# GpSimd scatter and gather loops of the MoE dispatch: a small Pool memset after each indirect DMA, into a new SBUF tensor

A Trainium2 kernel in raw Bass, reviewed for correctness before it was run.

## The reference

~~~python
import numpy as np
import jax
import jax.numpy as jnp
def _softmax(x, axis=-1):
    return jax.nn.softmax(x, axis=axis)
def _gelu(x):
    return jax.nn.gelu(x, approximate=True)
def _silu(x):
    return jax.nn.silu(x)
def _sigmoid(x):
    return jax.nn.sigmoid(x)
def _layernorm(x, axis=-1, eps=1e-05):
    m = jnp.mean(x, axis=axis, keepdims=True)
    v = jnp.var(x, axis=axis, keepdims=True)
    return (x - m) / jnp.sqrt(v + eps)
def _scatter_add(tgt, idx, src, axis=0):
    return tgt.at[idx].add(src)
def _segment_sum(src, seg, n):
    return jax.ops.segment_sum(src, seg, n)
kernel_name = 'mk_hybrid_d1_jaxref_r8_9e6b59'
def setup_inputs(seed: int=0):
    np.random.seed(seed)
    _w = jnp.asarray
    def _L0_attn_a_setup():
        import jax, jax.numpy as jnp
        import numpy as np
        NUM_HEADS = 16
        ROPE_BASE = 10000.0
        QK_GAIN_INIT = 12.0
        EPS = 1e-06
        ROPE_MASK = jnp.asarray(np.tile([1.0, 0.0], NUM_HEADS // 2), dtype=jnp.float32)
        def _rope_cos_sin(seqlen, head_dim, dtype):
            half = head_dim // 2
            inv_freq = ROPE_BASE ** (-jnp.arange(0, half, dtype=jnp.float32) / half)
            theta = jnp.arange(seqlen, dtype=jnp.float32)[:, None] * inv_freq[None, :]
            return (jnp.cos(theta).astype(dtype), jnp.sin(theta).astype(dtype))
        def _apply_rope(t, cos, sin):
            d2 = t.shape[-1] // 2
            t1, t2 = (t[..., :d2], t[..., d2:])
            c = cos[None, :, None, :]
            s = sin[None, :, None, :]
            return jnp.concatenate([t1 * c - t2 * s, t1 * s + t2 * c], axis=-1)
        def _unit_norm(t):
            return t * jax.lax.rsqrt(jnp.sum(t * t, axis=-1, keepdims=True) + EPS)
        key = jax.random.key(seed)
        k0, k1, k2 = jax.random.split(key, 3)
        B, S, Dm = (2, 256, 256)
        x = jax.random.normal(k0, (B, S, Dm), dtype=jnp.float32)
        w_qkv = jax.random.normal(k1, (Dm, 3 * Dm), dtype=jnp.float32) * Dm ** (-0.5)
        w_out = jax.random.normal(k2, (Dm, Dm), dtype=jnp.float32) * Dm ** (-0.5)
        q_gain = jnp.full((NUM_HEADS,), QK_GAIN_INIT, dtype=jnp.float32)
        return {'x': x, 'w_qkv': w_qkv, 'w_out': w_out, 'q_gain': q_gain}
    _L0_attn_a_in = _L0_attn_a_setup()
    def _L0_attn_b_setup():
        import jax, jax.numpy as jnp
        import numpy as np
        B, SQ, H = (2, 256, 256)
        NH = 16
        HN = H // NH
        key = jax.random.key(seed)
        ks = jax.random.split(key, 6)
        query = jax.random.normal(ks[0], (B, SQ, H), dtype=jnp.float32)
        k_in = jax.random.normal(ks[1], (B, SQ, H), dtype=jnp.float32)
        v_in = jax.random.normal(ks[2], (B, SQ, H), dtype=jnp.float32)
        Wqkv = jax.random.normal(ks[3], (3 * H, H), dtype=jnp.float32) * (1.0 / np.sqrt(H))
        Wproj = jax.random.normal(ks[4], (H, H), dtype=jnp.float32) * (1.0 / np.sqrt(H))
        bproj = jnp.zeros((H,), dtype=jnp.float32)
        return {'query': query, 'key': k_in, 'value': v_in, 'Wqkv': Wqkv, 'Wproj': Wproj, 'bproj': bproj}
    _L0_attn_b_in = _L0_attn_b_setup()
    def _L0_ffn_setup():
        import jax, jax.numpy as jnp
        import numpy as np
        B, T, D = (2, 128, 256)
        E, F, K = (64, 64, 4)
        S, HS = (2, 64 * 4)
        key = jax.random.key(seed)
        ks = jax.random.split(key, 9)
        s = 0.02
        f32 = jnp.float32
        return {'x': jax.random.normal(ks[0], (B, T, D), f32), 'router_w': jax.random.normal(ks[1], (D, E), f32) * s, 'router_bias': jnp.zeros((E,), f32), 'wg': jax.random.normal(ks[2], (E, D, F), f32) * s, 'wu': jax.random.normal(ks[3], (E, D, F), f32) * s, 'wd': jax.random.normal(ks[4], (E, F, D), f32) * s, 'swg': jax.random.normal(ks[5], (S, D, HS), f32) * s, 'swu': jax.random.normal(ks[6], (S, D, HS), f32) * s, 'swd': jax.random.normal(ks[7], (S, HS, D), f32) * s}
    _L0_ffn_in = _L0_ffn_setup()
    _d = {'L0_attn_a_x': _L0_attn_a_in['x'], 'L0_attn_a_w_qkv': _L0_attn_a_in['w_qkv'], 'L0_attn_a_w_out': _L0_attn_a_in['w_out'], 'L0_attn_a_q_gain': _L0_attn_a_in['q_gain'], 'L0_attn_b_key': _L0_attn_b_in['key'], 'L0_attn_b_value': _L0_attn_b_in['value'], 'L0_attn_b_Wqkv': _L0_attn_b_in['Wqkv'], 'L0_attn_b_Wproj': _L0_attn_b_in['Wproj'], 'L0_attn_b_bproj': _L0_attn_b_in['bproj'], 'L0_ffn_router_w': _L0_ffn_in['router_w'], 'L0_ffn_router_bias': _L0_ffn_in['router_bias'], 'L0_ffn_wg': _L0_ffn_in['wg'], 'L0_ffn_wu': _L0_ffn_in['wu'], 'L0_ffn_wd': _L0_ffn_in['wd'], 'L0_ffn_swg': _L0_ffn_in['swg'], 'L0_ffn_swu': _L0_ffn_in['swu'], 'L0_ffn_swd': _L0_ffn_in['swd']}
    _x0 = _d['L0_attn_a_x']
    _d['L0_attn_a_x'] = jax.random.normal(jax.random.fold_in(jax.random.key(seed), 1), (8, 256, 256), dtype=_x0.dtype)
    del _x0
    return _d
def reference(L0_attn_a_x, L0_attn_a_w_qkv, L0_attn_a_w_out, L0_attn_a_q_gain, L0_attn_b_key, L0_attn_b_value, L0_attn_b_Wqkv, L0_attn_b_Wproj, L0_attn_b_bproj, L0_ffn_router_w, L0_ffn_router_bias, L0_ffn_wg, L0_ffn_wu, L0_ffn_wd, L0_ffn_swg, L0_ffn_swu, L0_ffn_swd):
    def _L0_attn_a_ref(x, w_qkv, w_out, q_gain):
        import jax, jax.numpy as jnp
        import numpy as np
        NUM_HEADS = 16
        ROPE_BASE = 10000.0
        QK_GAIN_INIT = 12.0
        EPS = 1e-06
        ROPE_MASK = jnp.asarray(np.tile([1.0, 0.0], NUM_HEADS // 2), dtype=jnp.float32)
        def _rope_cos_sin(seqlen, head_dim, dtype):
            half = head_dim // 2
            inv_freq = ROPE_BASE ** (-jnp.arange(0, half, dtype=jnp.float32) / half)
            theta = jnp.arange(seqlen, dtype=jnp.float32)[:, None] * inv_freq[None, :]
            return (jnp.cos(theta).astype(dtype), jnp.sin(theta).astype(dtype))
        def _apply_rope(t, cos, sin):
            d2 = t.shape[-1] // 2
            t1, t2 = (t[..., :d2], t[..., d2:])
            c = cos[None, :, None, :]
            s = sin[None, :, None, :]
            return jnp.concatenate([t1 * c - t2 * s, t1 * s + t2 * c], axis=-1)
        def _unit_norm(t):
            return t * jax.lax.rsqrt(jnp.sum(t * t, axis=-1, keepdims=True) + EPS)
        B, S, Dm = x.shape
        H = NUM_HEADS
        D = Dm // H
        qkv = (x @ w_qkv).reshape(B, S, 3, H, D)
        q, k, v = (qkv[:, :, 0], qkv[:, :, 1], qkv[:, :, 2])
        q = _unit_norm(q)
        k = _unit_norm(k)
        cos, sin = _rope_cos_sin(S, D, x.dtype)
        m = ROPE_MASK[None, None, :, None]
        q = m * _apply_rope(q, cos, sin) + (1.0 - m) * q
        k = m * _apply_rope(k, cos, sin) + (1.0 - m) * k
        logits = jnp.einsum('bshd,bthd->bhst', q, k) * q_gain[None, :, None, None]
        causal = jnp.tril(jnp.ones((S, S), dtype=bool))
        logits = jnp.where(causal[None, None], logits, jnp.finfo(logits.dtype).min)
        attn = jax.nn.softmax(logits, axis=-1)
        y = jnp.einsum('bhst,bthd->bshd', attn, v).reshape(B, S, Dm)
        return y @ w_out
    def _L0_attn_b_ref(query, key, value, Wqkv, Wproj, bproj):
        import jax, jax.numpy as jnp
        import numpy as np
        B, SQ, H = (2, 256, 256)
        NH = 16
        HN = H // NH
        b, sq, h = query.shape
        nh, hn = (NH, HN)
        norm = 1.0 / jnp.sqrt(jnp.asarray(hn, query.dtype))
        x = jnp.transpose(query, (1, 0, 2)).reshape(sq * b, h)
        mixed = x @ Wqkv.T
        mixed = mixed.reshape(sq, b, nh, 3, hn)
        q = mixed[..., 0, :]
        k = mixed[..., 1, :]
        v = mixed[..., 2, :]
        q = q.reshape(sq, b * nh, hn).transpose(1, 0, 2)
        k = k.reshape(sq, b * nh, hn).transpose(1, 0, 2)
        v = v.reshape(sq, b * nh, hn).transpose(1, 0, 2)
        attn = jnp.einsum('gqd,gkd->gqk', q, k) * norm
        attn = jax.nn.softmax(attn, axis=-1)
        ctx = jnp.einsum('gqk,gkd->gqd', attn, v)
        ctx = ctx.reshape(nh, b, sq, hn)
        ctx = jnp.transpose(ctx, (2, 1, 0, 3)).reshape(sq * b, h)
        out = ctx @ Wproj.T + bproj
        out = out.reshape(sq, b, h)
        return jnp.transpose(out, (1, 0, 2))
    def _L0_ffn_ref(x, router_w, router_bias, wg, wu, wd, swg, swu, swd):
        import jax, jax.numpy as jnp
        import numpy as np
        B, T, D = (2, 128, 256)
        E, F, K = (64, 64, 4)
        S, HS = (2, 64 * 4)
        b, t, d = x.shape
        flat = x.reshape(b * t, d)
        n = flat.shape[0]
        logits = flat @ router_w
        scores = jax.nn.softmax(logits, axis=-1)
        _, topk_idx = jax.lax.top_k(logits + router_bias, K)
        topk_scores = jnp.take_along_axis(scores, topk_idx, axis=-1)
        topk_scores = topk_scores / topk_scores.sum(axis=-1, keepdims=True)
        comb = jnp.zeros((n, E), dtype=flat.dtype).at[jnp.arange(n)[:, None], topk_idx].set(topk_scores)
        g = jax.nn.silu(jnp.einsum('nd,edf->nef', flat, wg))
        u = jnp.einsum('nd,edf->nef', flat, wu)
        routed = jnp.einsum('ne,nef,efd->nd', comb, g * u, wd)
        sg = jax.nn.silu(jnp.einsum('nd,sdh->nsh', flat, swg))
        su = jnp.einsum('nd,sdh->nsh', flat, swu)
        shared = jnp.einsum('nsh,shd->nd', sg * su, swd)
        return (routed + shared).reshape(b, t, d)
    x = L0_attn_a_x
    x = x + _L0_attn_a_ref(_layernorm(x, axis=-1), L0_attn_a_w_qkv, L0_attn_a_w_out, L0_attn_a_q_gain)
    x = x + _L0_ffn_ref(_layernorm(x, axis=-1), L0_ffn_router_w, L0_ffn_router_bias, L0_ffn_wg, L0_ffn_wu, L0_ffn_wd, L0_ffn_swg, L0_ffn_swu, L0_ffn_swd)
    x = x + _L0_attn_b_ref(_layernorm(x, axis=-1), L0_attn_b_key, L0_attn_b_value, L0_attn_b_Wqkv, L0_attn_b_Wproj, L0_attn_b_bproj)
    x = x + _L0_ffn_ref(_layernorm(x, axis=-1), L0_ffn_router_w, L0_ffn_router_bias, L0_ffn_wg, L0_ffn_wu, L0_ffn_wd, L0_ffn_swg, L0_ffn_swu, L0_ffn_swd)
    return x
_drawn_inputs = setup_inputs
def setup_inputs(seed=0):
    import zlib
    import numpy as np
    out = dict(_drawn_inputs(seed))
    spreads = {'L0_attn_a_q_gain': (12.0, 0.2),
     'L0_attn_b_bproj': (0.0, 0.1),
     'L0_ffn_router_bias': (0.0, 0.8)}
    factors = {'L0_ffn_router_w': 8.0, 'L0_ffn_wg': 7.804, 'L0_ffn_wu': 7.742, 'L0_ffn_wd': 7.718}
    for name, (base, spread) in spreads.items():
        noise = np.random.default_rng([zlib.crc32(name.encode()), seed]).standard_normal(out[name].shape)
        drawn = base * np.exp(spread * noise) if base else spread * noise
        out[name] = jnp.asarray(drawn.astype(out[name].dtype))
    for name, factor in factors.items():
        out[name] = (out[name] * factor).astype(out[name].dtype)
    return out
~~~

## The kernel before

This version passed the check below.

Parts that the change does not touch are left out, as marked.

~~~python
from contextlib import ExitStack
import numpy as np
import concourse.bass as bass
from concourse import mybir
F32 = mybir.dt.float32
BF16 = mybir.dt.bfloat16
I32 = mybir.dt.int32
U32 = mybir.dt.uint32
ALU = mybir.AluOpType
ACT = mybir.ActivationFunctionType
AX = mybir.AxisListType
P = 128
B, S, D = 8, 256, 256
NT = B * S // P
TB = S // P
GT = 4
GROUPS = NT // GT
KC = D // P
H, HD = 16, 16
VW = 32
E, FF, K = 64, 64, 4
SH = 512
SC = SH // P
TERMS = [(0, 0), (0, 1), (1, 0), (1, 1), (0, 2), (2, 0)]
KR = len(TERMS) * HD
KM = KR + 24
NTILE = B * S * K // P + E
SLOTS = NTILE * P
EPS_LN, EPS_UNIT = 1e-5, 1e-6
GRING = 2 * TB * K
PAIRS = NTILE // 2
FIXED = PAIRS // 2
RING, XRING, YRING, FRING, GROUP = 4, 8, 4, 20, 4
FSLOTS, FGROUPS = FRING // GROUP, FIXED // GROUP
EMPTY = E + 128 * E
EARLY = 6
# ... lines 37 to 53 left out
def build(nc, t):
    with ExitStack() as ctx:
        def sb(name, shape, dt=F32):
            return ctx.enter_context(nc.sbuf_tensor(name, shape, dt))
        def signal(name, per_run=0):
            return Signal(ctx.enter_context(nc.semaphore(name)), per_run)
        X = sb("X", [P, NT, D])
# ... lines 61 to 73 left out
        ident = sb("ident", [P, P])
        cb = sb("cb", [P, 5 * P], BF16)
        identb, mask_s, mask_t, ltri, onesb = (cb[:, i * P:(i + 1) * P] for i in range(5))
        hot = sb("hot", [P, H])
        mparts = sb("mparts", [P, 2, TB, 24], BF16)
        negmax = sb("negmax", [P, 2, S], BF16)
        rotm = sb("rotm", [P, P])
        headsum = sb("headsum", [P, 32])
        tables = sb("tables", [P, 1024])
        headsel = tables[:, 0:512].rearrange("p (c n) -> p c n", c=2 * KC)
        cs = tables[:, 512:1024].rearrange("p (a n) -> p a n", a=2)
        gain = sb("gain", [P, KC])
        weights = [sb(f"weights{r}", [P, 2048]) for r in range(2)]
        wqk = [w[:, 0:1024].rearrange("p (c n) -> p c n", c=KC) for w in weights]
        wv = [w[:, 1024:1536].rearrange("p (c n) -> p c n", c=KC) for w in weights]
        wo = [w[:, 1536:2048].rearrange("p (c n) -> p c n", c=KC) for w in weights]
        bproj = sb("bproj", [P, D])
        rw = sb("rw", [P, KC, E])
        rb = sb("rb", [P, E])
        iot = sb("iot", [P, E])
        iotb = sb("iotb", [P, E], BF16)
        jcol = sb("jcol", [P, 1])
        swg = sb("swg", [P, KC, SH])
        swu = sb("swu", [P, KC, SH])
        swd = sb("swd", [P, SC, D])
        oh = sb("oh", [P, NT, K, E], BF16)
        comb = sb("comb", [P, NT, K])
        slot = sb("slot", [P, NT, K], I32)
        te = sb("te", [1, P // 2], I32)
        big = sb("big", [P, 2 * NT * D])
        v_all = big[:, 0:NT * D].rearrange("p (i h d) -> p i h d", i=NT, h=H)
        xn_all = big[:, 0:NT * D].rearrange("p (i d) -> p i d", i=NT)
        xnt_all = big[:, NT * D:].rearrange("p (c n) -> p c n", c=KC)
        y_all = big[:, NT * D:].rearrange("p (i d) -> p i d", i=NT)
        arena = sb("arena", [P, 12288])
        qs = [arena[:, 4096 * i:4096 * i + 2048].bitcast(BF16).rearrange("p (h n) -> p h n", h=H) for i in range(3)]
        ks = [arena[:, 4096 * i + 2048:4096 * i + 4096].bitcast(BF16).rearrange("p (h n) -> p h n", h=H) for i in range(3)]
        cload = arena[:, 0:5 * P]
        gu_slot = [arena[:, 2048 * i:2048 * i + 2048] for i in range(4)] + [weights[0][:, :]]
        down_slot = [arena[:, 8192 + 1024 * i:9216 + 1024 * i] for i in range(4)] + [tables[:, :]]
        fixed_gu = [gu_slot[i // GROUP][:, 512 * (i % GROUP):512 * (i % GROUP) + 512].rearrange("p (t n) -> p t n", t=2) for i in range(FRING)]
        fixed_d = [down_slot[i // GROUP][:, 256 * (i % GROUP):256 * (i % GROUP) + 256] for i in range(FRING)]
        spill = sb("spill", [P, 3072])
        over_gu = [spill[:, 512 * i:512 * i + 512].rearrange("p (t n) -> p t n", t=2) for i in range(RING)]
        over_d = [spill[:, 2048 + 256 * i:2304 + 256 * i] for i in range(RING)]
        xpair = [big[:, 512 * i:512 * i + 512].rearrange("p (t d) -> p t d", t=2) for i in range(XRING)]
        gring = [spill[:, D * i:D * (i + 1)] for i in range(12)] + [tables[:, D * i:D * (i + 1)] for i in range(GRING - 12)]
        tmp = sb("tmp", [P, 8800])
        qr = [tmp[:, 0:1024], tmp[:, 1024:2048]]
        sq = tmp[:, 2048:3072]
        nrm = tmp[:, 3072:3328]
        rinv = tmp[:, 3328:3584]
        qf = [tmp[:, 3584:4608], tmp[:, 4608:5632]]
        res = tmp[:, 5632:6656]
        rt = tmp[:, 6656:7168]
        pt = [at.bitcast(BF16).rearrange("p (s n) -> p s n", s=3) for at in (arena[:, 8192:9728], tmp[:, 7168:8704])]
        prob = [tmp[:, 512 * i:512 * i + 512] for i in range(8)]
        vb = [tmp[:, 4096 + 1024 * i:5120 + 1024 * i].rearrange("p (t h w) -> p t h w", t=TB, h=H) for i in range(3)]
        ot = [tmp[:, 7168 + 256 * i:7424 + 256 * i] for i in range(2)]
        yrow = tmp[:, 7680:8192]
        yt = tmp[:, 8192:8704]
        ytb = [arena[:, 1024 + 512 * i:1536 + 512 * i] for i in range(2)]
        mx = tmp[:, 8704:8736].rearrange("p (t h) -> p t h", h=H)
        hide = sb("hide", [P, 2 * P], BF16)
        masked = sb("masked", [P, 2, 3 * P], BF16)
        rs = tmp[:, 8752:8760]
        rem = tmp[:, 8760:8776]
        nmx = [sb(f"nmx{i}", [P, GT])[:, :] for i in range(2)]
        place_prod = spill[:, 0:1024]
        lb = spill[:, 0:256]
        pairk = spill[:, 256:512].bitcast(BF16).rearrange("p (a n) -> p a n", a=GT)
        slotmap = spill[:, 1024:1280].rearrange("p (i e) -> p i e", i=GT)
        far = spill[:, 1280:1536].rearrange("p (i e) -> p i e", i=GT)
        old_at, new_at, moved, grown, limit = (spill[:, 1536 + 64 * k:1600 + 64 * k] for k in range(5))
        tiles = [spill[:, 1856:1920], spill[:, 1920:1984]]
        cmp = spill[:, 1984:2048]
        ends = [spill[:, 2048:2112], spill[:, 2112:2176]]
        msk = [spill[:, 2176 + 128 * i:2304 + 128 * i].bitcast(BF16) for i in range(2)]
        msum = spill[:, 2432:2496].bitcast(BF16)
        cum = [spill[:, 2496:2528].bitcast(BF16), spill[:, 2528:2560].bitcast(BF16)]
        cumh = spill[:, 2560:2592].bitcast(BF16)
        m8 = spill[:, 2592:2624]
        i8 = spill[:, 2624:2656].bitcast(U32)
        idxb = spill[:, 2656:2664].bitcast(BF16)
        slotf = spill[:, 2664:2680]
        owner = spill[:, 2680:2684]
        tef = spill[:, 2684:2685]
        cnt_i = spill[:, 2688:2752].bitcast(I32)
        ntf = spill[:, 2752:2816]
        one64 = spill[:, 2816:2880]
        duo = sb("duo", [1, P])[:, :]
        scored = sb("scored", [P, NT * E + TB * K * E + 16])
        ex = scored[:, 0:NT * E].rearrange("p (i e) -> p i e", i=NT)
        prod = scored[:, NT * E:NT * E + TB * K * E]
        gk, gs, gr = (scored[:, NT * E + TB * K * E + a:NT * E + TB * K * E + b] for a, b in ((0, 8), (8, 10), (10, 12)))
        sth = [tmp[:, at:at + 512] for at in (2560, 3968)]
        sg = [[tmp[:, at:at + 512].rearrange("p (c n) -> p c n", c=2) for at in pair] for pair in ((4480, 8192), (7168, 7680))]
        late_th = [tmp[:, 2048 + 512 * i:2560 + 512 * i] for i in range(2)]
        late_g = [tmp[:, 3584 + 1024 * i:4608 + 1024 * i].rearrange("p (c n) -> p c n", c=SC) for i in range(2)]
        ypair = [tmp[:, 512 * i:512 * i + 512].rearrange("p (t d) -> p t d", t=2) for i in range(YRING)]
        xdt = [tmp[:, 5120 + 512 * i:5632 + 512 * i].rearrange("p (c n) -> p c n", c=KC) for i in range(4)]
        eh = [tmp[:, 2048 + 128 * i:2176 + 128 * i] for i in range(4)]
        eth = [tmp[:, 3456 + 128 * i:3584 + 128 * i] for i in range(2)]
        eg = [tmp[:, 3712 + 128 * i:3840 + 128 * i] for i in range(2)]
        zero = sb("zero", [P, D])
        ps = [ctx.enter_context(nc.psum_tensor(f"ps{i}", [P, 512], F32)) for i in range(8)]
        cload_in, heads_in = signal("cload_in"), signal("heads_in")
        consts_in, later_in, x_in = signal("consts_in"), signal("later_in"), [signal(f"x_in{q}") for q in range(4)]
        cast_done, setup_done = signal("cast_done"), signal("setup_done")
        phase_end = signal("phase_end")
        stat_done = signal("stat_done")
        ve_ready, rstd_ready = signal("ve_ready", 4 + B), signal("rstd_ready", 4 + B)
        xn_ready, xT_done, xt_ready = signal("xn_ready", 16), signal("xT_done", 8), signal("xt_ready", 8)
        qk_done, qk_raw = signal("qk_done", 16), signal("qk_raw", 16)
        v_done, v_out = signal("v_done", 8), signal("v_out", 8)
        sq_ready, ss_done, nrm_ready = signal("sq_ready"), signal("ss_done"), signal("nrm_ready")
        rinv_ready, spread_done, qn_ready, rot_done = signal("rinv_ready"), signal("spread_done"), signal("qn_ready"), signal("rot_done")
        rope_ready, qf_ready = signal("rope_ready"), signal("qf_ready")
        p1_ready, res_ready, p2_ready, p3_ready = (signal(n, 8) for n in ("p1_ready", "res_ready", "p2_ready", "p3_ready"))
        parts_stored = [signal(f"parts_stored{i}", 16 * 8 * B // 2) for i in range(2)]
        stack_in = [signal(f"stack_in{i}", 16 * len(TERMS) * 2 * (3 if i < 2 else 2)) for i in range(3)]
        vb_ready, vpad = signal("vb_ready", 8), signal("vpad", 1)
        s1_done, mx_ready, mT_done = signal("s1_done", 128), signal("mx_ready", 128), signal("mT_done", 16)
        hi_ready, rem_ready, mid_ready, lo_ready = (signal(n, 16) for n in ("hi_ready", "rem_ready", "mid_ready", "lo_ready"))
        hide_ready = signal("hide_ready")
        neg_out, neg_spread = signal("neg_out", 16), signal("neg_spread", 16)
        hot_ready = signal("hot_ready", 33)
        s2_done, exp_ready, pv_done = signal("s2_done", 128), signal("exp_ready", 128), signal("pv_done", 32)
        ot_ready, oT_done, rs_ready, y_ready = (signal(n, 32) for n in ("ot_ready", "oT_done", "rs_ready", "y_ready"))
        yT_done, yt_ready, op_done, x_added = (signal(n) for n in ("yT_done", "yt_ready", "op_done", "x_added"))
        rT_done = signal("rT_done", 8)
        lg_read = signal("lg_read", GROUPS)
        xnt_ready, gate = signal("xnt_ready", 8), signal("gate", 4 * B)
        lg_done, nmx_ready, ex_ready = signal("lg_done", GROUPS), signal("nmx_ready", GROUPS), signal("ex_ready", GROUPS)
        topk = signal("topk")
        msk_ready, rank_done, rank_out = signal("msk_ready", GROUPS), signal("rank_done", GROUPS), signal("rank_out", GROUPS)
        cum_ready, rp_ready = signal("cum_ready", GROUPS), signal("rp_ready", NT)
        slot_ready, tef_ready, teT_done, te_ready = signal("slot_ready", 4), signal("tef_ready", 1), signal("teT_done", 1), signal("te_ready", 1)
        zeroed, scattered = signal("zeroed"), signal("scattered", 16 * NT * K)
        gu_done, sth_ready, sga_ready, sg_ready = signal("gu_done", 16), signal("sth_ready", 16), signal("sga_ready", 16), signal("sg_ready", 16)
        sd_done, sx_added = signal("sd_done", 8), signal("sx_added", 8)
        fixed_in = [signal(f"fixed_in{i}", 80 * len(range(i, FGROUPS, FSLOTS))) for i in range(FSLOTS)]
        over_in = [signal(f"over_in{i}", 64 * FIXED // RING) for i in range(RING)]
        xd_in = [signal(f"xd_in{i}", 16 * PAIRS // XRING) for i in range(XRING)]
        y_out = [signal(f"y_out{i}", 16 * PAIRS // YRING) for i in range(YRING)]
        eT_done, ext_ready, egu_done, eth_ready = (signal(n, PAIRS) for n in ("eT_done", "ext_ready", "egu_done", "eth_ready"))
        eg_ready, eh_ready, ed_done, ya_ready, yv_ready = (signal(n, PAIRS) for n in ("eg_ready", "eh_ready", "ed_done", "ya_ready", "yv_ready"))
        y_zeroed = signal("y_zeroed")
        g_in = [signal(f"g_in{i}", 16 * NT * K // GRING) for i in range(GRING)]
        g_used = signal("g_used", NT * K)
        bstat_done, baggr_done = signal("bstat_done"), signal("baggr_done")
        bve_ready, bsd_ready, brstd_ready, stored = signal("bve_ready"), signal("bsd_ready"), signal("brstd_ready"), signal("stored")
        FIRST = ("ident", "wqk0", "wv0")
        SECOND = ("gain", "headsum", "headsel", "rotm", "cs")
        CONSTS = [(cload, "cload"), (ident[:, :], "ident"), (rotm[:, :], "rotm"), (headsum[:, :], "headsum"), (headsel, "headsel"),
                  (cs, "cs"), (gain[:, :], "gain"), (bproj[:, :], "bproj"), (rw[:, :, :], "rw"),
                  (rb[:, :], "rb"), (iot[:, :], "iot"), (jcol[:, :], "jcol"), (swg[:, :, :], "swg"),
                  (swu[:, :, :], "swu"), (swd[:, :, :], "swd")]
        for r in range(2):
            CONSTS += [(wqk[r], f"wqk{r}"), (wv[r], f"wv{r}"), (wo[r], f"wo{r}")]
        LATER = 16 * (len(CONSTS) - len(FIRST) - len(SECOND) - 1)
        x_tiles = t["x"].rearrange("b (t p) d -> p (b t) d", p=P)
        out_tiles = t["out"].rearrange("b (t p) d -> p (b t) d", p=P)
        parts = t["parts"]
        xd, yd = t["xd"], t["yd"]
        epsu = sb("epsu", [P, 1])[:, :]
        bias_added, stat_a = signal("bias_added"), signal("stat_a", 2 * B)
        yT1_done, yt1_ready, op1_done, x1_added = (signal(n) for n in ("yT1_done", "yt1_ready", "op1_done", "x1_added"))
        stat_b, settled = signal("stat_b"), signal("settled")
        pairk_ready, msum_ready = signal("pairk_ready", GROUPS), signal("msum_ready", GROUPS)
        cum0, cum_half, disp = signal("cum0"), signal("cum_half", GROUPS), signal("disp")
        disp_base = [0]
        block = ctx.enter_context(nc.Block())
        barriers = {}
        def barrier(e, name):
            barriers[name] = barriers.get(name, 0) + 1
            e.drain().then_inc(phase_end.sem, 1)
            e.wait_ge(phase_end.sem, 3 * barriers[name])
        def down_bank(j, half):
            return ps[4 + j % 2 * 2 + half]
        def over_pair(m):
            return m // 2 + m % 2 * (FIXED // 2)
        def rows_of(table, s):
            first_row = (s // 2 if s % 2 == 0 else FIXED + over_pair(s // 2)) * 2 * P
            return table[first_row:first_row + 2 * P, :].rearrange("(t p) d -> p t d", p=P)
        def load_fixed(e, g):
            i, e0 = g % FSLOTS, 2 * GROUP * g
            gu = gu_slot[i].rearrange("p (e n) -> p e n", e=2 * GROUP)
            dn = down_slot[i].rearrange("p (m a n) -> p m a n", m=GROUP, a=2)
            e.dma_start(gu, t["we"][e0:e0 + 2 * GROUP, :, 0:4 * FF].rearrange("e p n -> p e n")).then_inc(fixed_in[i].sem, 16)
            down = t["we"][e0:e0 + 2 * GROUP, :, 4 * FF:].rearrange("(m t) (a f) n -> t a f m n", t=2, a=2)
            for half in range(2):
                for a in range(2):
                    e.dma_start(dn[FF * half:FF * half + FF, :, a, :], down[half, a]).then_inc(fixed_in[i].sem, 16)
        def score_bank(n):
            return ps[(0, 1, 5)[n % 3]]
        def causal(r):
            return r == 0
        def turn_bank(r, b):
            return ps[7] if b >= TB else ps[b if r == 0 else 2 + b]
        def rank_bank(r, g):
            return ps[6] if g else ps[1 if r == 0 else 4]
        @block.sync
        def _(sp):
            source = {name: dst for dst, name in CONSTS}
            def load_x(q):
                sp.dma_start(X[:, q * NT // 4:(q + 1) * NT // 4, :], x_tiles[:, q * NT // 4:(q + 1) * NT // 4, :]).then_inc(x_in[q].sem, 16)
            load_x(0)
            for name in FIRST:
                sp.dma_start(source[name], t[name]).then_inc(consts_in.sem, 16)
            load_x(1)
# ... lines 285 to 337 left out
                                     w[:, 4 * FF:].rearrange("(a f) n -> f a n", a=2), cond=(pv & 127) < E).then_inc(over_in[i].sem, 16)
                sp.wait_ge(*s2_done(r, B * H))
                if r == 1:
                    sp.wait_ge(op1_done.sem, B)
                if r == 0:
                    sp.wait_ge(op_done.sem, B)
                for g in range(FSLOTS):
                    load_fixed(sp, g)
                if r == 0:
                    for b in range(B):
                        n = NTILE // B
                        sp.dma_start(yd.rearrange("(p a) d -> p a d", a=NTILE)[64:, b * n:b * n + n, :],
                                     zero[64:, :].rearrange("p (a d) -> p a d", a=1).broadcast_to([64, n, D])).then_inc(y_zeroed.sem, 16)
                sp.wait_ge(*te_ready(r, 1))
                for m in range(RING):
                    load_over(m)
                for m in range(RING, FIXED):
                    sp.wait_ge(*ed_done(r, 2 * (m - RING) + 2))
                    load_over(m)
            for i in range(0, NT, TB):
                sp.wait_ge(*g_used(1, (i + TB) * K))
                sp.dma_start(out_tiles[:, i:i + TB, :], X[:, i:i + TB, :]).then_inc(stored.sem, 16)
            sp.wait_ge(stored.sem, 16 * NT // TB)
        @block.gpsimd
        def _(pool):
            pool.memset(mhalf[:, :], -0.5).then_inc(vpad.sem, 1)
            pool.wait_ge(vpad.sem, 1)
            for r in range(2):
                def mark_heads(i):
                    pool.tensor_copy(ks[i][KR:KM, :, :], hot[KR:KM, :].rearrange("p (h o) -> p h o", o=1).broadcast_to([KM - KR, H, S])
                                     ).then_inc(hot_ready.sem, 1)
                def root_quarter(q):
                    tiles = slice(4 * q, 4 * q + 4)
                    pool.wait_ge(*ve_ready(r, q + 1))
                    pool.tensor_tensor(rstd[:, tiles], ve[:, tiles], mhalf[:, tiles], ALU.pow).then_inc(rstd_ready.sem, 1)
                if r == 0:
                    root_quarter(0)
                    root_quarter(1)
                    pool.wait_ge(cload_in.sem, 16 * 7)
                    pool.tensor_copy(cb[:, :], cload).then_inc(cast_done.sem, 1)
                    pool.wait_ge(cast_done.sem, 1)
                    mark_heads(0)
                    pool.wait_ge(*hot_ready(r, 1))
                    root_quarter(2)
                    root_quarter(3)
                pool.wait_ge(*v_out(r, 8))
                pool.wait_ge(*p3_ready(r, B))
                for i in range(3):
                    pool.memset(vb[i][:, :, :, HD:HD + 1], 1.0)
                    pool.memset(vb[i][:, :, :, HD + 1:VW], 0.0).then_inc(vpad.sem, 1)
                pool.wait_ge(vpad.sem, 1 + 3 * (r + 1))
                def copy_v(b):
                    if b >= 2:
                        pool.wait_ge(*neg_spread(r, b * 2 - 2))
                    if b >= 3:
                        pool.wait_ge(*pv_done(r, (b - 2) * 4))
                    pool.tensor_copy(vb[b % 3][:, :, :, 0:HD], v_all[:, b * TB:(b + 1) * TB, :, :]).then_inc(vb_ready.sem, 1)
                def spread_maxima(b, q):
                    pool.wait_ge(*neg_out(r, b * 2 + q + 1))
                    pool.wait_ge(*vb_ready(r, min(b + 2, B)))
                    pool.tensor_copy(qs[b % 3][KR:KM, 8 * q:8 * q + 8, :],
                                     negmax[KR:KM, q:q + 1, :].broadcast_to([KM - KR, 8, S])).then_inc(neg_spread.sem, 1)
                def normal_rows(b):
                    tiles, nth = slice(b * TB, b * TB + TB), (4 if r == 0 else 0) + b + 1
                    pool.wait_ge(*ve_ready(r, nth))
                    pool.tensor_tensor(rstd[:, tiles], ve[:, tiles], mhalf[:, tiles], ALU.pow).then_inc(rstd_ready.sem, 1)
                    pool.wait_ge(*rstd_ready(r, nth))
                    for i in range(b * TB, b * TB + TB):
                        pool.tensor_scalar(xn_all[:, i, :], X[:, i, :], mv[:, i, 0:1], rstd[:, i:i + 1],
                                           ALU.subtract, ALU.mult).then_inc(rp_ready.sem, 1)
                    pool.wait_ge(*rp_ready(r, b * TB + TB))
                copy_v(0)
                copy_v(1)
                for s in range(B + 1):
                    if s >= 1:
                        spread_maxima(s - 1, 1)
                        if s + 1 < B:
                            copy_v(s + 1)
                    if s < B:
                        spread_maxima(s, 0)
                    if s < B and r == 1:
                        xb = X[:, s * TB:s * TB + TB, :]
                        pool.wait_ge(*neg_spread(r, 2 * s + 1))
                        pool.tensor_tensor(xb, xb, bproj[:, :].rearrange("p (a d) -> p a d", a=1).broadcast_to([P, TB, D]),
                                           ALU.add).then_inc(bias_added.sem, 1)
                        pool.wait_ge(bias_added.sem, s + 1)
                    if s == 0:
                        for i in range(2):
                            pool.wait_ge(*parts_stored[i](r, 128 * B // 2))
                    if s >= 2 and r == 0:
                        pool.wait_ge(*neg_spread(r, min(2 * s + 1, 2 * B)))
                        normal_rows(s - 2)
                pool.wait_ge(*neg_spread(r, 2 * B))
                if r == 1:
                    for b in range(B):
                        normal_rows(b)
                pool.wait_ge(zeroed.sem, 16 * B)
                for i in range(NT):
                    if r == 0 and i == TB:
                        normal_rows(B - 1)
                    if i % 4 == 0:
                        pool.wait_ge(*slot_ready(r, i // 4 + 1))
                    for k in range(K):
                        pool.indirect_dma_start(xd[:, :], bass.IndirectOffsetOnAxis(ap=slot[:, i, k:k + 1], axis=0),
                                                xn_all[:, i, :], None).then_inc(scattered.sem, 16)
                def load_rows(s):
                    i = s % XRING
                    if s % 2 == 0:
                        pool.dma_start(xpair[i], rows_of(xd, s)).then_inc(xd_in[i].sem, 16)
                    else:
                        pv = pool.value_load(te[0:1, over_pair(s // 2):over_pair(s // 2) + 1], min_val=0, max_val=EMPTY)
                        pool.dma_start(xpair[i], rows_of(xd, s), cond=(pv & 127) < E).then_inc(xd_in[i].sem, 16)
                def store_over(s):
                    pv = pool.value_load(te[0:1, over_pair(s // 2):over_pair(s // 2) + 1], min_val=0, max_val=EMPTY)
                    pool.wait_ge(*ya_ready(r, s + 1))
                    pool.wait_ge(*yv_ready(r, s + 1))
                    pool.dma_start(rows_of(yd, s), ypair[s % YRING], cond=(pv & 127) < E).then_inc(y_out[s % YRING].sem, 16)
                pool.wait_ge(*te_ready(r, 1))
                pool.wait_ge(*scattered(r, 16 * NT * K))
                pool.wait_ge(y_zeroed.sem, 16 * B)
                for s in range(XRING):
                    load_rows(s)
                for s in range(PAIRS):
                    if s + XRING < PAIRS:
                        pool.wait_ge(*eT_done(r, s + 1))
                        load_rows(s + XRING)
                    if s >= 3 and s % 2 == 0:
                        store_over(s - 3)
                store_over(PAIRS - 3)
                store_over(PAIRS - 1)
                for i in range(YRING):
                    pool.wait_ge(*y_out[i](r, 16 * PAIRS // YRING))
                for b in range(B):
                    for m in range(TB * K):
                        n = b * TB * K + m
                        if n >= GRING:
                            pool.wait_ge(*g_used(r, n - GRING + 1))
                        pool.indirect_dma_start(gring[n % GRING], None, yd[:, :],
                                                bass.IndirectOffsetOnAxis(ap=slot[:, b * TB + m % TB, m // TB:m // TB + 1], axis=0)
                                                ).then_inc(g_in[n % GRING].sem, 16)
        @block.tensor
        def _(pe):
            pe.wait_ge(consts_in.sem, 16 * len(FIRST))
            def late_in(run, b, half):
                pe.wait_ge(*sg_ready(run, 2 * b + half))
                for w, bank in ((swg, ps[4]), (swu, ps[5])):
                    for j in range(2):
                        ch = half * 2 + j
                        for c in range(KC):
                            mm = pe.matmul(bank[:, j * S:(j + 1) * S], w[:, c, ch * P:(ch + 1) * P],
                                           xnt_all[:, c, b * S:b * S + S], start=(c == 0), stop=(c == KC - 1))
                mm.then_inc(gu_done.sem, 1)
            def late_out(run, b):
                pe.wait_ge(*sg_ready(run, 2 * b + 2))
                pe.wait_ge(*sx_added(run, b))
                for tt in range(TB):
                    for ch in range(SC):
                        mm = pe.matmul(ps[6][:, tt * D:(tt + 1) * D], late_g[(b - EARLY) % 2][:, ch, tt * P:(tt + 1) * P],
                                       swd[:, ch, :], start=(ch == 0), stop=(ch == SC - 1))
                mm.then_inc(sd_done.sem, 1)
            for r in range(2):
                if r == 1:
                    barrier(pe, "pe")
                def scores(b, h):
                    i, n = b % 3, b * H + h
                    if h == 0:
                        pe.wait_ge(*stack_in[i](r, 16 * len(TERMS) * 2 * (b // 3 + 1)))
                    pe.wait_ge(*mx_ready(r, n - 2))
                    bank = score_bank(n)
                    for tt in range(TB):
                        keys = (tt + 1) * P if causal(r) else S
                        at = tt * P if causal(r) else tt * S
                        mm = pe.matmul(bank[:, at:at + keys], qs[i][0:KR, h, tt * P:(tt + 1) * P],
                                       ks[i][0:KR, h, 0:keys], start=True, stop=True)
                    mm.then_inc(s1_done.sem, 1)
                def project_step(s, i, has):
                    if has[0]:
                        pe.wait_ge(*xn_ready(r, s * 2 + 2))
                        pe.wait_ge(*xt_ready(r, s))
                        for tt in range(TB):
                            for c in range(KC):
                                mm = pe.transpose(ps[0][:, c * S + tt * P:c * S + tt * P + P],
                                                  xn[:, tt, c * P:(c + 1) * P], ident[:, :])
                        mm.then_inc(xT_done.sem, 1)
                    if has[1] and r == 0:
                        if isinstance(s, int) and s == 1:
                            pe.wait_ge(heads_in.sem, 16 * len(SECOND))
                        pe.wait_ge(sq_ready.sem, s)
                        pe.wait_ge(nrm_ready.sem, s - 1)
                        for c in range(2 * KC):
                            mm = pe.matmul(ps[4][32 * c:32 * c + 32, 0:S], headsum[:, :], sq[:, c * S:(c + 1) * S],
                                           start=True, stop=True)
                        mm.then_inc(ss_done.sem, 1)
                    if has[0]:
                        pe.wait_ge(*xt_ready(r, s + 1))
                        for side in range(2):
                            pe.wait_ge(*qk_raw(r, s * 2))
                            for j in range(2):
                                col = side * D + j * P
                                for c in range(KC):
                                    mm = pe.matmul(ps[1 + side][:, j * S:(j + 1) * S], wqk[r][:, c, col:col + P],
                                                   xt[:, c, :], start=(c == 0), stop=(c == KC - 1))
                            mm.then_inc(qk_done.sem, 1)
                    if has[1] and r == 0:
                        pe.wait_ge(rinv_ready.sem, s)
                        pe.wait_ge(qn_ready.sem, (s - 1) * 3)
                        for c in range(2 * KC):
                            mm = pe.matmul(ps[5 + c // 2 * 2][:, c % 2 * S:c % 2 * S + S], headsel[:, c, :], rinv,
                                           start=True, stop=True)
                        mm.then_inc(spread_done.sem, 1)
                        if isinstance(s, int) and s == B:
                            pe.wait_ge(cast_done.sem, 1)
                            pe.wait_ge(later_in.sem, LATER)
                            pe.wait_ge(*qk_raw(r, 2 * B))
                            scores(0, 0)
                            scores(0, 1)
                    if has[0]:
                        pe.wait_ge(*v_out(r, s))
                        for tt in range(TB):
                            for c in range(KC):
                                mm = pe.matmul(ps[3][:, tt * D:(tt + 1) * D], xt[:, c, tt * P:(tt + 1) * P],
                                               wv[r][:, c, :], start=(c == 0), stop=(c == KC - 1))
                        mm.then_inc(v_done.sem, 1)
                    if has[1] and r == 0:
                        pe.wait_ge(qn_ready.sem, s * 3)
                        pe.wait_ge(rope_ready.sem, (s - 1) * 2)
                        for side in range(2):
                            mm = pe.matmul(ps[6][:, side * S:(side + 1) * S], rotm[:, :],
                                           qf[1 - i][:, side * 512:side * 512 + S], start=True, stop=True)
                        mm.then_inc(rot_done.sem, 1)
                if r == 0:
                    pipeline(pe, B, 2, 2, project_step)
                    pe.wait_ge(rope_ready.sem, 2 * B)
                    pe.wait_ge(nrm_ready.sem, B)
                else:
                    late_in(0, EARLY, 0)
                    late_in(0, EARLY, 1)
                    late_out(0, EARLY)
                    for b in range(B):
                        if b in (2, 3):
                            late_in(0, EARLY + 1, b - 2)
                        if b == 4:
                            late_out(0, EARLY + 1)
                        project_step(b, b % 2, (True, False))
                    pe.wait_ge(*qk_raw(r, 2 * B))
                early_scores = 2 if r == 0 else 0
# ... lines 584 to 1495 left out
EVEN_FIRST = list(range(0, H, 2)) + list(range(1, H, 2))
def constants():
# ... lines 1498 to 1519 left out
    return dict(cload=cload, ident=eye, rotm=rotm, cs=cs, headsum=headsum, headsel=headsel,
                iot=np.tile(np.arange(E, dtype=np.float32), (P, 1)), jcol=np.arange(P, dtype=np.float32)[:, None])
def chunked(w):
    return w.reshape(-1, P, w.shape[1]).transpose(1, 0, 2)
def layout(v):
# ... lines 1525 to 1534 left out
    a["bproj"] = np.tile(g["L0_attn_b_bproj"], (P, 1))
    a["rw"], a["rb"] = chunked(g["L0_ffn_router_w"]), np.tile(g["L0_ffn_router_bias"], (P, 1))
# ... lines 1537 to 1543 left out
def kernel(**inputs):
# ... lines 1545 to 1548 left out
    t = {k[3:]: nc.dram_tensor(k, a.shape, F32, kind="ExternalInput").ap() for k, a in arrays.items()}
    t["out"] = nc.dram_tensor("out", (B, S, D), F32, kind="ExternalOutput").ap()
    t["parts"] = nc.dram_tensor("parts", (B, 3, 2 * D, S), BF16, kind="Internal").ap()
    t["xd"] = nc.dram_tensor("xd", (SLOTS, D), F32, kind="Internal").ap()
    t["yd"] = nc.dram_tensor("yd", (SLOTS, D), F32, kind="Internal").ap()
# ... lines 1554 to 1557 left out
~~~

## The change

The change spaces out the indirect DMAs that GpSimd issues back to back, both in the scatter of normalised rows into `xd` and in the gather of expert outputs from `yd`. After each `indirect_dma_start`, Pool clears a private 128-column scratch tensor `rest`, a short piece of engine work that separates one descriptor generation from the next. The routing, the data moved and all semaphore counts stay as they were.

~~~diff
--- before.py
+++ after.py
@@ -175,8 +175,9 @@
         eh = [tmp[:, 2048 + 128 * i:2176 + 128 * i] for i in range(4)]
         eth = [tmp[:, 3456 + 128 * i:3584 + 128 * i] for i in range(2)]
         eg = [tmp[:, 3712 + 128 * i:3840 + 128 * i] for i in range(2)]
         zero = sb("zero", [P, D])
+        rest = sb("rest", [P, 128])
         ps = [ctx.enter_context(nc.psum_tensor(f"ps{i}", [P, 512], F32)) for i in range(8)]
         cload_in, heads_in = signal("cload_in"), signal("heads_in")
         consts_in, later_in, x_in = signal("consts_in"), signal("later_in"), [signal(f"x_in{q}") for q in range(4)]
         cast_done, setup_done = signal("cast_done"), signal("setup_done")
@@ -439,8 +440,9 @@
                         pool.wait_ge(*slot_ready(r, i // 4 + 1))
                     for k in range(K):
                         pool.indirect_dma_start(xd[:, :], bass.IndirectOffsetOnAxis(ap=slot[:, i, k:k + 1], axis=0),
                                                 xn_all[:, i, :], None).then_inc(scattered.sem, 16)
+                        pool.memset(rest[:, :], 0.0)
                 def load_rows(s):
                     i = s % XRING
                     if s % 2 == 0:
                         pool.dma_start(xpair[i], rows_of(xd, s)).then_inc(xd_in[i].sem, 16)
@@ -474,8 +476,9 @@
                             pool.wait_ge(*g_used(r, n - GRING + 1))
                         pool.indirect_dma_start(gring[n % GRING], None, yd[:, :],
                                                 bass.IndirectOffsetOnAxis(ap=slot[:, b * TB + m % TB, m // TB:m // TB + 1], axis=0)
                                                 ).then_inc(g_in[n % GRING].sem, 16)
+                        pool.memset(rest[:, :], 0.0)
         @block.tensor
         def _(pe):
             pe.wait_ge(consts_in.sem, 16 * len(FIRST))
             def late_in(run, b, half):
~~~

## The check

The check is the build for the chip, then a run in the instruction-level simulator with its race detector on. The run must end, and the outputs must be finite and agree with the reference within bounds. The ways it can end:

A. it passes
B. a data race: two accesses to the same memory (SBUF, PSUM or DRAM) that nothing orders, a PSUM bank conflict among them
C. a semaphore race: a wait that different increments can meet, or an increment or clear that is not ordered with a wait and can change what the wait sees
D. deadlock or hang: instructions wait on each other for ever, whether the build finds the cycle, the simulator stops, or the run times out
E. NaN or inf turns up in an output or on the way
F. wrong values: finite, but they differ from the reference by more than the check allows
G. a read of memory that was never written or still holds another tile's data, or an access out of bounds
H. the build refuses the kernel: no space, an operand or instruction that the hardware rules do not allow, or a check of the builder such as low-precision accumulation
I. the chip stops the program with an error

## The review, before the run

**Contents of `rest`.** `rest = sb("rest", [P, 128])` is its own allocation, not a view of `big`, `tmp`, `spill` or `tables`. Only `pool.memset(rest[:, :], 0.0)` touches it, at two sites. Nothing reads it, so it carries no stale value, NaN or layout into the result. There is no cross-engine pair and no DMA on it.

**Same-engine write after write.** This is the doubtful place.
- The scatter loop runs `NT * K` = 64 times and the gather loop `B * TB * K` = 64 times. That is 128 memsets per run and 256 in all, on the same bytes, with no `then_inc` and no Pool self-wait after each one.
- In the gather, `g_used` waits begin at n = 16 (`GRING` = 2·2·4), but they prove nothing about an earlier memset.
- The Trainium skill's GPSIMD reference says consecutive Pool instructions are no barrier between the Q7 cores. The hazard it names is reading partitions that another core wrote. Here each core rewrites its own 16 partitions, in its own order, with the same zero.
- The old code already relies on in-order Pool completion. The memset of `vb[i][:, :, :, HD:HD + 1]` has no increment, and consumers are covered only by the increment on a later Pool instruction.
- The self-waits in the Pool code include ones that guard a read after a write or a hand-off: `vpad` before `mhalf` is read, `rstd_ready`, `rp_ready`. None visible guards a plain rewrite of dead scratch.
- A strict detector that asks for observed completion even between two writes of one engine would report a race here.

**Scatter ordering.**
- The DMA reads `slot[:, i, k:k + 1]` and `xn_all[:, i, :]`. `slot_ready(r, i // 4 + 1)` still covers the first and `rp_ready` inside `normal_rows` the second.
- The increments remain on the DMA: 64 × 16 = 1024 per run. This matches `signal("scattered", 16 * NT * K)` and the wait `scattered(r, 16 * NT * K)`.
- `.then_inc(scattered.sem, 16)` closes before the memset, so no increment moved.

**Gather ordering.**
- 64 gathers over 16 slots is 4 per slot, so 4 × 16 = 64 per run. This equals `16 * NT * K // GRING`.
- Reuse of `gring[n % GRING]` still waits for `g_used(r, n - GRING + 1)`, before the DMA and unmoved.
- `yd` is complete first through the `y_out[i]` waits.

**Deadlock.** A memset has no wait and always retires. Pool takes no part in the `phase_end` barrier in the shown code. Other engines only see later work from Pool. The `g_used` dependency points from consumers to Pool exactly as before.

**SBUF space.**
- The shown tensors sum to about 50,812 fp32 words per partition, or 203,248 bytes. The large ones are `arena` 12288, `tmp` 8800, `big` 8192, `X` 4096, `weights` 4096, `spill` 3072 and `oh` 2048.
- The Trainium skill's SBUF page gives about 208 KiB usable, which is 53,248 words. About 2,436 words remain for the omitted declarations.
- Those must hold `xn` and `xt` (about 512 each) plus small statistics such as `mv`, `ve`, `rstd` and `mhalf`, probably 1,200 to 1,500 words together.
- The new 128 words should then fit with several hundred to spare. The omitted lines leave a small risk.

**Operand rules.** It is a Pool memset of an fp32 SBUF tensor with 128 partitions, unit stride and no PSUM. The same engine already issues memsets.

**Timing.** At about one element per cycle, a memset costs on the order of 0.1 µs plus dispatch. 256 of them are harmless to a run limit. Contention with VectorE for the shared port only delays work.

**Numerics.** No arithmetic changes. Row selection, `comb` weights and accumulation order are as before.

**Least trust:** the unsynchronised repeated writes to `rest`, then the unseen SBUF remainder.

Chances: A 0.75, B 0.14, C 0.01, D 0.02, E 0.01, F 0.01, G 0.01, H 0.04, I 0.01.

Forecast: A

## The result

The version failed with a data race.

~~~text
RaceCondition: Single-core race (core 0)
WRITE(rest) without proper synchronization with prior op WRITE(rest) which is Pool instruction #65, but this WRITE is only synchronized with Pool instructions through #63.
Prior Instruction I-4767 :  PL Memset out=[dt.float32@rest_set:[[128, 128], [1, 128]]] mode=Const constant=0 
Current Instruction I-4771 :  PL Memset out=[dt.float32@rest_set:[[128, 128], [1, 128]]] mode=Const constant=0 
~~~

## The repair

A later version passed the same check. Against the failing version:

~~~diff
--- before.py
+++ after.py
@@ -170,19 +170,19 @@
         sg = [[tmp[:, at:at + 512].rearrange("p (c n) -> p c n", c=2) for at in pair] for pair in ((4480, 8192), (7168, 7680))]
         late_th = [tmp[:, 2048 + 512 * i:2560 + 512 * i] for i in range(2)]
         late_g = [tmp[:, 3584 + 1024 * i:4608 + 1024 * i].rearrange("p (c n) -> p c n", c=SC) for i in range(2)]
         ypair = [tmp[:, 512 * i:512 * i + 512].rearrange("p (t d) -> p t d", t=2) for i in range(YRING)]
         xdt = [tmp[:, 5120 + 512 * i:5632 + 512 * i].rearrange("p (c n) -> p c n", c=KC) for i in range(4)]
         eh = [tmp[:, 2048 + 128 * i:2176 + 128 * i] for i in range(4)]
         eth = [tmp[:, 3456 + 128 * i:3584 + 128 * i] for i in range(2)]
         eg = [tmp[:, 3712 + 128 * i:3840 + 128 * i] for i in range(2)]
         zero = sb("zero", [P, D])
-        rest = sb("rest", [P, 128])
+        pause_at = sb("pause_at", [P, 128])
         ps = [ctx.enter_context(nc.psum_tensor(f"ps{i}", [P, 512], F32)) for i in range(8)]
         cload_in, heads_in = signal("cload_in"), signal("heads_in")
         consts_in, later_in, x_in = signal("consts_in"), signal("later_in"), [signal(f"x_in{q}") for q in range(4)]
         cast_done, setup_done = signal("cast_done"), signal("setup_done")
         phase_end = signal("phase_end")
         stat_done = signal("stat_done")
         ve_ready, rstd_ready = signal("ve_ready", 4 + B), signal("rstd_ready", 4 + B)
         xn_ready, xT_done, xt_ready = signal("xn_ready", 16), signal("xT_done", 8), signal("xt_ready", 8)
         qk_done, qk_raw = signal("qk_done", 16), signal("qk_raw", 16)
@@ -238,18 +238,20 @@
         parts = t["parts"]
         xd, yd = t["xd"], t["yd"]
         epsu = sb("epsu", [P, 1])[:, :]
         bias_added, stat_a = signal("bias_added"), signal("stat_a", 2 * B)
         yT1_done, yt1_ready, op1_done, x1_added = (signal(n) for n in ("yT1_done", "yt1_ready", "op1_done", "x1_added"))
         stat_b, settled = signal("stat_b"), signal("settled")
         pairk_ready, msum_ready = signal("pairk_ready", GROUPS), signal("msum_ready", GROUPS)
         cum0, cum_half, disp = signal("cum0"), signal("cum_half", GROUPS), signal("disp")
         disp_base = [0]
+        paused = signal("paused")
+        pauses = [0]
         block = ctx.enter_context(nc.Block())
         barriers = {}
         def barrier(e, name):
             barriers[name] = barriers.get(name, 0) + 1
             e.drain().then_inc(phase_end.sem, 1)
             e.wait_ge(phase_end.sem, 3 * barriers[name])
         def down_bank(j, half):
             return ps[4 + j % 2 * 2 + half]
         def over_pair(m):
@@ -357,18 +359,22 @@
                     load_over(m)
             for i in range(0, NT, TB):
                 sp.wait_ge(*g_used(1, (i + TB) * K))
                 sp.dma_start(out_tiles[:, i:i + TB, :], X[:, i:i + TB, :]).then_inc(stored.sem, 16)
             sp.wait_ge(stored.sem, 16 * NT // TB)
         @block.gpsimd
         def _(pool):
             pool.memset(mhalf[:, :], -0.5).then_inc(vpad.sem, 1)
             pool.wait_ge(vpad.sem, 1)
+            def pause():
+                pauses[0] += 1
+                pool.memset(pause_at[:, :], 0.0).then_inc(paused.sem, 1)
+                pool.wait_ge(paused.sem, pauses[0])
             for r in range(2):
                 def mark_heads(i):
                     pool.tensor_copy(ks[i][KR:KM, :, :], hot[KR:KM, :].rearrange("p (h o) -> p h o", o=1).broadcast_to([KM - KR, H, S])
                                      ).then_inc(hot_ready.sem, 1)
                 def root_quarter(q):
                     tiles = slice(4 * q, 4 * q + 4)
                     pool.wait_ge(*ve_ready(r, q + 1))
                     pool.tensor_tensor(rstd[:, tiles], ve[:, tiles], mhalf[:, tiles], ALU.pow).then_inc(rstd_ready.sem, 1)
                 if r == 0:
@@ -435,19 +441,19 @@
                 pool.wait_ge(zeroed.sem, 16 * B)
                 for i in range(NT):
                     if r == 0 and i == TB:
                         normal_rows(B - 1)
                     if i % 4 == 0:
                         pool.wait_ge(*slot_ready(r, i // 4 + 1))
                     for k in range(K):
                         pool.indirect_dma_start(xd[:, :], bass.IndirectOffsetOnAxis(ap=slot[:, i, k:k + 1], axis=0),
                                                 xn_all[:, i, :], None).then_inc(scattered.sem, 16)
-                        pool.memset(rest[:, :], 0.0)
+                        pause()
                 def load_rows(s):
                     i = s % XRING
                     if s % 2 == 0:
                         pool.dma_start(xpair[i], rows_of(xd, s)).then_inc(xd_in[i].sem, 16)
                     else:
                         pv = pool.value_load(te[0:1, over_pair(s // 2):over_pair(s // 2) + 1], min_val=0, max_val=EMPTY)
                         pool.dma_start(xpair[i], rows_of(xd, s), cond=(pv & 127) < E).then_inc(xd_in[i].sem, 16)
                 def store_over(s):
                     pv = pool.value_load(te[0:1, over_pair(s // 2):over_pair(s // 2) + 1], min_val=0, max_val=EMPTY)
@@ -471,19 +477,19 @@
                     pool.wait_ge(*y_out[i](r, 16 * PAIRS // YRING))
                 for b in range(B):
                     for m in range(TB * K):
                         n = b * TB * K + m
                         if n >= GRING:
                             pool.wait_ge(*g_used(r, n - GRING + 1))
                         pool.indirect_dma_start(gring[n % GRING], None, yd[:, :],
                                                 bass.IndirectOffsetOnAxis(ap=slot[:, b * TB + m % TB, m // TB:m // TB + 1], axis=0)
                                                 ).then_inc(g_in[n % GRING].sem, 16)
-                        pool.memset(rest[:, :], 0.0)
+                        pause()
         @block.tensor
         def _(pe):
             pe.wait_ge(consts_in.sem, 16 * len(FIRST))
             def late_in(run, b, half):
                 pe.wait_ge(*sg_ready(run, 2 * b + half))
                 for w, bank in ((swg, ps[4]), (swu, ps[5])):
                     for j in range(2):
                         ch = half * 2 + j
                         for c in range(KC):
~~~

## Which parts matter

Each of these was run through the same check:

- only the part of the repair at lines 247 to 247 (from `block = ctx.enter_context(nc.Block())`) of the failing version: failed with a data race, as before

## Why

**The fault.** Both loops end a trip with `pool.memset(rest[:, :], 0.0)`. It always writes the same 128 columns, carries no `then_inc`, and is followed by no Pool wait on it. The next trip writes the same bytes, and between trips of the same loop, on all but one trip (named below), nothing tells Pool that the earlier write finished. The check treats that as two unordered writes, even though one engine issues both.

**The order of events.**
- In run 0, `normal_rows(6)` ends with `pool.wait_ge(*rp_ready(r, b * TB + TB))`. Pool has then observed its earlier compute work.
- The scatter loop follows. `slot_ready` is awaited only when `i % 4 == 0`, before the `k` loop.
- Inside that loop the order is DMA, memset, DMA, memset, with no wait between. The second memset has no observed completion of the first.
- The DMA between them does not help. It increments `scattered`, which Pool awaits only after the whole loop, and it does not itself wait for the memset.

**Reading the message.** Both operands are `rest_set` over `[[128, 128], [1, 128]]`. The prior write is Pool instruction #65, and the current one is synchronised only through #63. So Pool's last observed completion lies before the earlier memset.

Counting the shown Pool compute instructions before the scatter loop of run 0:
- 7 up to the last `root_quarter`;
- 6 memsets of `vb`;
- 8 from `copy_v`;
- 16 from `spread_maxima`;
- 7 × 3 = 21 from `normal_rows(0)` to `normal_rows(6)`.

That makes 58. The scatter loop adds 64 memsets before any gather, so #65 falls in the first scatter loop. The numbering rule is not shown (whether DMAs or other operations count), so the exact trip stays open.

In run 0 the `rp_ready` wait inside `normal_rows(B - 1)` at `i == TB` would cover the first eight memsets, but it comes after all eight have already been issued with nothing ordering one after another. In the gather, `g_used` follows the gathered data and carries no increment from a memset.

**What the repair does.** `pause()` attaches `.then_inc(paused.sem, 1)` to the memset and then executes `pool.wait_ge(paused.sem, pauses[0])`. `pauses` is a running Python count over both loops and both runs: 64 + 64 per run, 256 in all. `paused` is raised only by these memsets, so each wait can be met only by the memset just issued and those before it. Every later write then follows an observed completion. The declarations `paused = signal("paused")` and `pauses = [0]` support this but do nothing alone: that part was run by itself and failed with a data race as before. The rename of `rest` to `pause_at` has nothing to do with the fault.

**Cure or silence.** The repair really orders the writes. It also holds the next DMA back until the memset has completed, which the failing version did not do.

**Not settled.** No run separates the scatter site from the gather site, or the increment from the wait. Whether the gather memsets alone would be reported is not run. Nothing shown measures the effect on timing.

## On a chip

Probably only the checker objects to this instance: nothing reads `rest`, and every write stores the same 0.0, so any order leaves the same bytes (from the code). The Trainium skill's page "GPSIMD Engine Reference" says each Q7 core serves its own 16 partitions of every instruction, and the stale-read hazard it reports needs a reader of another core's partitions, which is absent here. No chip run is shown.

## The review in hindsight

The review found the exact place, put it under "Least trust", and wrote that a strict detector "would report a race here". It then gave B 0.14 and forecast A.

The step that went wrong is the use of "The old code already relies on in-order Pool completion." as precedent. The sentence is true of the `vb` memsets, but the example does not bear on the question. The two `vb` memsets write disjoint columns, `HD:HD + 1` and `HD + 1:VW`, and the later increment is used with a wait. That shows a later completion covering an earlier one; it does not show an unwaited rewrite being accepted.

"None visible guards a plain rewrite of dead scratch" was likewise no evidence. The printed Pool code of the passing version contains no overlapping rewrite by a Pool compute instruction without some Pool wait on later progress in between. For example, `copy_v` reuses `vb[b % 3]` only after `pool.wait_ge(*neg_spread(r, b * 2 - 2))`, a semaphore that Pool itself raises. Searching for one unwaited overlapping Pool write in the passing version, and finding none, would have shown that the new pattern had no precedent.

The harmlessness of the values was also allowed to weigh, though the check asks about ordering. The counts for `scattered` and `g_in`, and the judgement that nothing reads `rest`, were right.

## What to carry to other kernels

A write that Pool repeats on the same bytes needed an observed completion in between, in this check, even though the value is constant and nobody reads it; no other engine was tried here. When a loop gains a scratch instruction, look for a `then_inc` on it and a wait before the next trip. Before citing existing code as precedent, confirm that its two accesses overlap and that no wait stands between them.
